# A change to a kernel

A Trainium2 kernel in Tile for eight cores. Each change is traced through the code before it is run; then its result is given, and at the end why.

## The inputs

From the reference program:

~~~python
kernel_name = 'mk_prb_d1_jaxref_r4_d640e3'
~~~

The reference program's inputs, by name, type and shape, before any split over the cores:

~~~text
L0_attn_hidden_states: bfloat16 [16, 512, 256]
L0_attn_up_w: bfloat16 [512, 256]
L0_attn_gate_w: bfloat16 [512, 256]
L0_attn_conv_w: bfloat16 [512, 4]
L0_attn_conv_b: bfloat16 [512]
L0_attn_q_w: bfloat16 [64, 512]
L0_attn_k_w: bfloat16 [64, 512]
L0_attn_g_w: bfloat16 [64, 512]
L0_attn_g_b: bfloat16 [64]
L0_attn_tau_w: bfloat16 [64, 512]
L0_attn_tau_b: bfloat16 [64]
L0_attn_ig_w1: bfloat16 [16, 512]
L0_attn_ig_w2: bfloat16 [512, 16]
L0_attn_ig_b2: bfloat16 [512]
L0_attn_residual_weight: bfloat16 [512]
L0_attn_norm_weight: bfloat16 [512]
L0_attn_down_w: bfloat16 [256, 512]
L0_ffn_w1_w: bfloat16 [1024, 256]
L0_ffn_w1_s: bfloat16 [1024]
L0_ffn_w2_w: bfloat16 [1024, 256]
L0_ffn_w2_s: bfloat16 [1024]
L0_ffn_h1_w: bfloat16 [1024, 1024]
L0_ffn_h1_s: bfloat16 [1024]
L0_ffn_h2_w: bfloat16 [1024, 1024]
L0_ffn_h2_s: bfloat16 [1024]
L0_ffn_w3_w: bfloat16 [256, 1024]
L0_ffn_w3_s: bfloat16 [256]
~~~

## The kernel

This version passes the check below.

~~~python
import numpy as np
import ml_dtypes
from concourse import mybir
from concourse.bass import AP
BF = mybir.dt.bfloat16
F = mybir.dt.float32
U8 = mybir.dt.uint8
AF = mybir.ActivationFunctionType
OP = mybir.AluOpType
ALL8 = ("core_a", "core_b", "hbm")
def input_shard_spec():
    return {
        "L0_attn_hidden_states": (ALL8, None, None),
        "L0_ffn_w1_w": (ALL8, None),
        "L0_ffn_w2_w": (ALL8, None),
        "L0_ffn_h1_w": (ALL8, None),
        "L0_ffn_h2_w": (ALL8, None),
        "L0_ffn_w3_w": (None, ALL8),
    }
LEVELS_FINE = (16, 8, 4, 2, 1)
def _masks():
    m = np.zeros((128, 6, 32), np.uint8)
    j = np.arange(32)[:, None]
    i = np.arange(32)[None, :]
    for n, h in enumerate(LEVELS_FINE):
        ok = (j // (2 * h) == i // (2 * h)) & (j % (2 * h) < h) & (i % (2 * h) >= h)
        m[:, n, :] = np.tile(ok, (4, 1))
    m[:, 5, :] = np.tile(j == i, (4, 1))
    return m
def kernel(tc, ins, outs):
    nc = tc.nc
    V, G, S, T = nc.vector, nc.gpsimd, nc.scalar, nc.tensor
    A = lambda n: ins["L0_attn_" + n]
    W = lambda n: ins["L0_ffn_" + n]
    import contextlib
    with contextlib.ExitStack() as es:
        p = es.enter_context(tc.sbuf_pool(name="main", bufs=1))
        wk = es.enter_context(tc.sbuf_pool(name="work", bufs=2))
        pp = es.enter_context(tc.psum_pool(name="psum", bufs=1))
        def mm():
            return pp.tile([128, 512], F, tag="mm", bufs=6, name="mm")
        def tp(shape, dt):
            return pp.tile(shape, dt, tag="tp", bufs=2, name="tp")
        EN = mybir.EngineType
        es.enter_context(tc.manual_schedule(engines={EN.Activation, EN.DVE, EN.PE, EN.Pool, EN.SP}))
        ident = p.tile([128, 128], BF, name="ident")
        x_sb = p.tile([128, 8, 256], BF, name="x_sb")
        xv = A("hidden_states").rearrange("b (t p) d -> p b t d", p=128)
        w12 = p.tile([128, 2, 256], BF, name="w12")
        upw = p.tile([128, 4, 256], BF, name="upw", tag="sh0")
        h1w = p.tile([128, 1024], BF, name="h1w", tag="sh1")
        qkgt = p.tile([128, 2, 512], BF, name="qkgt", tag="sh2")
        gatew = p.tile([128, 4, 256], BF, name="gatew", tag="downT")
        ig1w = p.tile([16, 512], BF, name="ig1w")
        ig2w = p.tile([128, 4, 16], BF, name="ig2w")
        h2w = p.tile([128, 1024], BF, name="h2w", tag="sh4")
        w3w = p.tile([128, 2, 128], BF, name="w3w")
        downw = p.tile([128, 2, 512], BF, name="downw", tag="sh5")
        cwb = p.tile([128, 4, 4], BF, name="cwb")
        msk = p.tile([128, 6, 32], U8, name="msk")
        NA, NB = 22, 30
        vrowA = p.tile([NA, 128], BF, name="vrowA")
        vrowB = p.tile([NB, 128], BF, name="vrowB")
        off, vsrc = {}, {}
        for vrow, grp in ((vrowA, (("cb", A("conv_b"), 4), ("s1", W("w1_s"), 8), ("s2", W("w2_s"), 8), ("s3", W("w3_s"), 2))),
                          (vrowB, (("sh1", W("h1_s"), 8), ("sh2", W("h2_s"), 8), ("igb", A("ig_b2"), 4),
                                   ("rw", A("residual_weight"), 4), ("nw", A("norm_weight"), 4)))):
            r0 = 0
            for nm, src, n in grp:
                off[nm] = (vrow is vrowB, r0)
                vsrc[nm] = (vrow[r0:r0 + n, :], src.rearrange("(t p) -> t p", p=128))
                r0 += n
        for nm in ("g_b", "tau_b"):
            off[nm] = (True, r0)
            vsrc[nm] = (vrowB[r0:r0 + 1, :].rearrange("o (b k) -> o b k", b=2), A(nm).rearrange("(o b k) -> o b k", o=1, b=1).to_broadcast([1, 2, 64]))
            r0 += 1
        col = lambda nm, i=0: vecs[off[nm][0]][:, off[nm][1] + i:off[nm][1] + i + 1]
        Q, Q2 = nc.sync.dma_start, nc.scalar.dma_start
        Q3 = nc.gpsimd.dma_start
        Q(out=x_sb[:, 0:2, :], in_=xv[:, 0, 0:2])
        Q2(out=ident[:], in_=nc.inline_tensor(np.eye(128, dtype=ml_dtypes.bfloat16), name="identity_c")[:, :])
        Q(out=w12[:, 0], in_=W("w1_w")[:, :])
        Q2(out=w12[:, 1], in_=W("w2_w")[:, :])
        Q(out=x_sb[:, 2:4, :], in_=xv[:, 0, 2:4])
        Q(out=upw[:], in_=A("up_w").rearrange("(t p) i -> p t i", p=128))
        Q(out=x_sb[:, 4:8, :], in_=xv[:, 1])
        Q(out=h1w[:], in_=W("h1_w")[:, :])
        for k in ("s1", "s2", "cb", "s3"):
            Q3(out=vsrc[k][0], in_=vsrc[k][1])
        Q(out=cwb[:], in_=A("conv_w").rearrange("(t p) w -> p t w", p=128))
        for k in ("sh1", "sh2", "igb", "rw", "nw", "g_b", "tau_b"):
            Q(out=vsrc[k][0], in_=vsrc[k][1])
        Q(out=h2w[:], in_=W("h2_w")[:, :])
        Q(out=w3w[:], in_=W("w3_w").rearrange("(t p) c -> p t c", p=128))
        for n, nm in enumerate(("q_w", "k_w", "g_w", "tau_w")):
            Q(out=qkgt[64 * (n % 2):64 * (n % 2) + 64, n // 2, :], in_=A(nm)[:, :])
        Q(out=ig1w[:], in_=A("ig_w1")[:, :])
        Q(out=ig2w[:], in_=A("ig_w2").rearrange("(t p) r -> p t r", p=128))
        Q(out=gatew[:], in_=A("gate_w").rearrange("(t p) i -> p t i", p=128))
        Q(out=downw[:], in_=A("down_w").rearrange("(t p) d -> p t d", p=128))
        Q(out=msk[:], in_=nc.inline_tensor(_masks(), name="level_masks_c")[:, :, :])
        epsc = p.tile([128, 1], F, name="epsc")
        zeros = p.tile([128, 512], BF, name="zeros", tag="ksq")
        V.memset(zeros[:], 0.0)
        V.memset(epsc[:], 1e-5)
        S.preload_act_table_set("natural_log_exp_and_others")
        mhalf = p.tile([128, 8], F, name="mhalf")
        V.memset(mhalf[:], -0.5)
        lnc = p.tile([128, 1], F, name="lnc")
        V.memset(lnc[:], float(8 * np.log(2.0)))
        ones1 = p.tile([128, 2], BF, name="ones1")
        V.memset(ones1[:], 1.0)
        onesf = p.tile([128, 1], F, name="onesf")
        V.memset(onesf[:], 1.0)
        xT = p.tile([128, 4, 2, 516], BF, name="xT", tag="r2")
        V.memset(xT[:, :, :, 0:4], 0.0)
        ones_bd = p.tile([128, 128], BF, name="ones_bd")
        V.memset(ones_bd[:], 0.0)
        V.memset(ones_bd[0:64, 0:64], 1.0)
        V.memset(ones_bd[64:128, 64:128], 1.0)
        igA = p.tile([128, 4, 32], BF, name="igA")
        V.memset(igA[:], 0.0)
        igB = p.tile([128, 4, 4, 32], BF, name="igB")
        V.memset(igB[:], 0.0)
        fd = p.tile([128, 2, 4, 32], BF, name="fd")
        AT = p.tile([128, 2, 4, 512], BF, name="AT")
        G.memset(fd[:], 0.0)
        for b in range(2):
            base = AT[:, b, 0, 0:128]
            (ps_, pn_), (is_, in_) = base.ap
            G.memset(AP(base.tensor, base.offset, [(ps_, pn_), (640, 4), (is_, in_)]), 0.0)
        st = p.tile([128, 8, 6], F, name="st")
        mv = p.tile([128, 8, 2], F, name="mv")
        rstd = p.tile([128, 8], F, name="rstd")
        xn = p.tile([128, 8, 256], BF, name="xn", tag="sh8")
        xnT = p.tile([128, 2, 1024], BF, name="xnT")
        mA = p.tile([128, 4, 128], BF, name="mA")
        mB = p.tile([128, 8, 128], BF, name="mB", tag="sh6")
        mC = p.tile([128, 10, 128], BF, name="mC", tag="sh7")
        eA = p.tile([128, 8, 4, 128], BF, name="eA", tag="r1")
        eB = p.tile([128, 8, 8, 128], BF, name="eB", tag="r0")
        eC = p.tile([128, 8, 10, 128], BF, name="eC")
        shT = p.tile([128, 4, 2, 512], BF, name="shT")
        sg = p.tile([128, 4, 2, 512], BF, name="sg")
        hA = p.tile([128, 8, 1024], BF, name="hA")
        hB = p.tile([128, 8, 1024], BF, name="hB")
        vecs = [p.tile([128, NA], F, name="vecA"), p.tile([128, NB], F, name="vecB")]
        cw = p.tile([128, 4, 4], F, name="cw")
        gbh = p.tile([128, 5], F, name="gbh")
        def transposed(src, name, idx, eng):
            out = p.tile([128, 2, 512], BF, name=name)
            ps = tp([128, 2, 4, 128], BF)
            for a in range(2):
                for c in range(4):
                    T.transpose(ps[:, a, c, :], idx(src, a, c), ident[:])
            eng(out[:], ps[:].rearrange("p a c d -> p a (c d)"))
            return out
        def warm(n):
            ps = mm()
            for _ in range(n):
                T.matmul(ps[:], lhsT=zeros[:, 0:128], rhs=zeros[:], start=True, stop=True)
        def stat(*tiles):
            for t in tiles:
                V.bn_stats(st[:, t, :], x_sb[:, t, :])
            for t in tiles:
                V.bn_aggr(mv[:, t, :], st[:, t, :])
        def rstd_of(b):
            sl = slice(4 * b, 4 * b + 4)
            S.activation(rstd[:, sl], mv[:, sl, 1], AF.Ln, bias=epsc[:, 0:1])
            S.activation(rstd[:, sl], rstd[:, sl], AF.Exp, scale=-0.5)
        def vec_of(i, vrow, n):
            ps = tp([128, n], BF)
            T.transpose(ps[:], vrow[:], ident[0:n, 0:n])
            V.tensor_copy(vecs[i][:], ps[:])
        def normed(*tiles, E=V):
            for t in tiles:
                E.tensor_scalar(xn[:, t, :], x_sb[:, t, :], mv[:, t, 0:1], rstd[:, t:t + 1], op0=OP.subtract, op1=OP.mult)
        def xnT_of(b, e0, e1):
            for kt, e in ((0, e0), (1, e1)):
                ps = tp([128, 4, 128], BF)
                for t in range(4):
                    T.transpose(ps[:, t, :], xn[:, 4 * b + t, kt * 128:kt * 128 + 128], ident[:])
                e(xnT[:, kt, 512 * b:512 * b + 512], ps[:].rearrange("p t c -> p (t c)"))
        def up(t, b, ev):
            ps = mm()
            for kt in range(2):
                T.matmul(ps[:], lhsT=upT[:, kt, t * 128:t * 128 + 128], rhs=xnT[:, kt, b * 512:b * 512 + 512], start=kt == 0, stop=kt == 1)
            ev(xT[:, t, b, 4:516], ps[:])
        def gate(t, b):
            ps = mm()
            for kt in range(2):
                T.matmul(ps[:], lhsT=gateT[:, kt, t * 128:t * 128 + 128], rhs=xnT[:, kt, b * 512:b * 512 + 512], start=kt == 0, stop=kt == 1)
            th = p.tile([128, 512], F, name="th", tag=f"th{(t + b) % 2}")
            S.activation(th[:], ps[:], AF.Tanh, scale=0.5)
            V.scalar_tensor_tensor(sg[:, t, b, :], th[:], 1.0, ps[:], op0=OP.add, op1=OP.mult)
        cvs = {}
        def conv(t, E, b0=0, b1=2):
            if t not in cvs:
                cvs[t] = wk.tile([128, 2, 512], BF, name=f"c0_{t}", bufs=1)
            c0 = cvs[t][:, b0:b1]
            c1 = p.tile([128, b1 - b0, 512], BF, name="c1", tag="th0" if E is V else "th1")
            if E is G:
                E.tensor_scalar(c0, xT[:, t, b0:b1, 1:513], cw[:, t, 0:1], col("cb", t), op0=OP.mult, op1=OP.add)
            else:
                S.activation(c0, xT[:, t, b0:b1, 1:513], AF.Identity, bias=col("cb", t), scale=cw[:, t, 0:1])
            yield
            for j in range(1, 4):
                E.tensor_scalar(c1[:], xT[:, t, b0:b1, 1 + j:513 + j], cw[:, t, j:j + 1], 0.0, op0=OP.mult, op1=OP.add)
                yield
                E.tensor_tensor(c0, c0, c1[:], op=OP.add)
                yield
        def conv_silu(t):
            S.activation(shT[:, t], cvs[t][:], AF.Silu)
        def l1(b, m):
            pa, pb = mm(), mm()
            for w, ps in ((0, pa), (1, pb)):
                for kt in range(2):
                    T.matmul(ps[:], lhsT=eA[:, m, 2 * w + kt, :], rhs=xnT[:, kt, b * 512:b * 512 + 512], start=kt == 0, stop=kt == 1)
            sil = wk.tile([128, 512], BF, name="sil", bufs=3)
            S.activation(sil[:], pa[:], AF.Silu, scale=col("s1", m))
            V.scalar_tensor_tensor(hA[:, m, b * 512:b * 512 + 512], pb[:], col("s2", m), sil[:], op0=OP.mult, op1=OP.mult)
        def take(gen, n):
            for _ in range(n):
                if next(gen, 0) == 0:
                    return
        with tc.collective(replica_groups=[list(range(8))], shared_outs=[eA[:], eB[:], eC[:]], sems=3) as cc:
            def share(i, e, m):
                n = cc.remote_dma_broadcast_einops(e[:], m[:], remote_sem=cc.sems[i], repeat="R p f g -> S p R f g")
                cc.wait_inc(cc.sems[i], n, acquire=[e[:]])
            warm(6)
            ps = tp([128, 4, 128], BF)
            for n in range(4):
                T.transpose(ps[:, n, :], w12[:, n // 2, (n % 2) * 128:(n % 2) * 128 + 128], ident[:])
            S.copy(mA[:], ps[:])
            share(0, eA, mA)
            warm(2)
            stat(0, 1, 2, 3)
            rstd_of(0)
            normed(0, 1)
            normed(3, E=G)
            normed(2)
            stat(4, 5, 6)
            upT = transposed(upw, "upT", lambda s, a, c: s[:, c, a * 128:a * 128 + 128], S.copy)
            warm(2)
            pB = pp.tile([128, 8, 128], BF, tag="mm", bufs=6, name="mm")
            for n in range(8):
                T.transpose(pB[:, n, :], h1w[:, n * 128:n * 128 + 128], ident[:])
            xnT_of(0, S.copy, V.tensor_copy)
            warm(2)
            S.copy(mB[:], pB[:])
            stat(7)
            rstd_of(1)
            normed(4, 5, 6, 7)
            up(2, 0, S.copy)
            up(0, 0, S.copy)
            vec_of(0, vrowA, NA)
            V.tensor_copy(cw[:], cwb[:])
            up(1, 0, V.tensor_copy)
            up(3, 0, V.tensor_copy)
            S.preload_act_table_set("silu_and_others")
            xnT_of(1, V.tensor_copy, V.tensor_copy)
            l1(0, 0)
            l1(0, 1)
            cA, cB, cC = conv(2, G), conv(0, V), conv(1, V)
            up(2, 1, V.tensor_copy)
            up(0, 1, S.copy)
            share(1, eB, mB)
            take(cA, 2)
            l1(0, 2)
            take(cB, 1)
            up(1, 1, S.copy)
            up(3, 1, S.copy)
            take(cB, 2)
            l1(0, 3)
            take(cB, 1)
            take(cA, 2)
            for n in range(2):
                G.tensor_scalar(w3w[:, n, :], w3w[:, n, :], col("s3", n), None, op0=OP.mult)
            ps = tp([128, 8, 128], BF)
            for n in range(8):
                T.transpose(ps[:, n, :], h2w[:, n * 128:n * 128 + 128], ident[:])
            S.copy(mC[:, 0:8], ps[:])
            take(cA, 2)
            l1(0, 4)
            take(cB, 1)
            l1(0, 5)
            take(cB, 1)
            take(cC, 1)
            l1(0, 6)
            take(cB, 1)
            l1(0, 7)
            take(cC, 1)
            ps = tp([128, 2, 128], BF)
            for n in range(2):
                T.transpose(ps[:, n, :], w3w[:, n, :], ident[:])
            S.copy(mC[:, 8:10], ps[:])
            share(2, eC, mC)
            take(cA, 1)
        cD, cE = conv(3, G, 1, 2), conv(3, V, 0, 1)
        take(cD, 7)
        for m in range(8):
            l1(1, m)
            if m < 5:
                take(cC, 1)
            if m == 1:
                conv_silu(0)
            if m == 2:
                V.tensor_copy(igB[:, :, :, 0:16], ig2w[:].unsqueeze(2).to_broadcast([128, 4, 4, 16]))
            if m == 3:
                wT = transposed(qkgt, "wT", lambda s, a, c: s[:, a, c * 128:c * 128 + 128], S.copy)
            if m == 4:
                ps = tp([128, 4, 16], BF)
                for c_i in range(4):
                    T.transpose(ps[:, c_i, :], ig1w[:, c_i * 128:c_i * 128 + 128], ident[0:16, 0:16])
                S.copy(igA[:, :, 0:16], ps[:])
                take(cE, 1)
            if m in (5, 6):
                take(cE, 1)
            if m == 5:
                conv_silu(1)
            if m == 6:
                ig2T = p.tile([128, 512], BF, name="ig2T", tag="mA")
                ps = tp([128, 4, 128], BF)
                for c_i in range(4):
                    T.transpose(ps[:, c_i, :], igB[:, c_i].rearrange("p g r -> p (g r)"), ident[:])
                S.copy(ig2T[:], ps[:].rearrange("p c d -> p (c d)"))
                vec_of(1, vrowB, NB)
        take(cE, 4)
        V.tensor_scalar(gbh[:, 0:1], col("tau_b"), 0.5, None, op0=OP.mult)
        V.tensor_scalar(gbh[:, 1:5], vecs[1][:, off["igb"][1]:off["igb"][1] + 4], 0.5, None, op0=OP.mult)
        conv_silu(2)
        conv_silu(3)
        S.preload_act_table(AF.Gelu)
        hC = hA
        outb = p.tile([128, 8, 256], BF, name="outb", tag="sh8")
        acc = p.tile([128, 8, 256], F, name="acc")
        queue = []
        def hidden_group(src, dst, e, snm, m, t0, t1):
            def mms():
                ps = mm()
                for k in range(8):
                    T.matmul(ps[:, 0:t1 - t0], lhsT=e[:, m, k, :], rhs=src[:, k, t0:t1], start=k == 0, stop=k == 7)
                return ps
            return mms, lambda ps: S.activation(dst[:, m, t0:t1], ps[:, 0:t1 - t0], AF.Gelu, scale=col(snm, m))
        def final_group(tt):
            def mms():
                ps = mm()
                for k in range(8):
                    T.matmul(ps[:, 0:256], lhsT=hC[:, k, tt * 128:tt * 128 + 128], rhs=eC[:, k, 8:10, :].rearrange("p a c -> p (a c)"), start=k == 0, stop=k == 7)
                return ps
            return mms, lambda ps: V.tensor_add(outb[:, tt, :], ps[:, 0:256], acc[:, tt, :])
        gath = [p.tile([128, 8, n, 256], BF, name=f"gath{i}", tag=f"r{i}") for i, n in enumerate((4, 2, 2))]
        ov = outs[0].rearrange("(r b) (t p) d -> p r b t d", p=128, b=2)
        ccs = []
        def send(i, dst, t0, t1):
            if not ccs:
                ccs.append(es.enter_context(tc.collective(replica_groups=[list(range(8))], shared_outs=[g_[:] for g_ in gath], sems=4)))
            cc = ccs[0]
            n = cc.remote_dma_broadcast_einops(dst, outb[:, t0:t1, :], remote_sem=cc.sems[i], repeat="R p f g -> S p R f g")
            cc.wait_inc(cc.sems[i], n, acquire=[dst])
            for tt in range(t0, t1):
                nc.sync.dma_start(out=ov[:, :, tt // 4, tt % 4, :], in_=dst[:, :, tt - t0, :])
        def sender(group, *a):
            mms, ev = group
            def ev2(ps):
                ev(ps)
                send(*a)
            return mms, ev2
        def h1g(b, m):
            return hidden_group(hA, hB, eB, "sh1", m, 512 * b, 512 * b + 512)
        def h2g(m, t0, t1):
            return hidden_group(hB, hC, eC, "sh2", m, t0, t1)
        queue += [h1g(0, m) for m in range(8)] + [h1g(1, m) for m in range(4)] + [h2g(m, 0, 512) for m in range(8)]
        queue += [final_group(0), final_group(1), final_group(2), sender(final_group(3), 0, gath[0][:], 0, 4)]
        queue += [h1g(1, m) for m in range(4, 8)] + [h2g(m, 512, 768) for m in range(8)] + [h2g(0, 768, 1024)]
        queue += [final_group(4), sender(final_group(5), 1, gath[1][:], 4, 6)]
        queue += [h2g(m, 768, 1024) for m in range(1, 8)]
        queue += [sender(final_group(6), 2, gath[2][:, :, 0:1, :], 6, 7), sender(final_group(7), 3, gath[2][:, :, 1:2, :], 7, 8)]
        held = []
        def ffn(n=1, hold=False):
            for _ in range(min(n, len(queue))):
                mms, ev = queue.pop(0)
                ps = mms()
                held.append((ev, ps))
                if not hold:
                    release()
        def release():
            while held:
                ev, ps = held.pop(0)
                ev(ps)
        vtok = p.tile([128, 8, 512], BF, name="vtok")
        vT = p.tile([128, 4, 2, 512], BF, name="vT", tag="vx")
        zs = []
        def z_of(b):
            ps = tp([128, 512], F)
            for g_ in range(4):
                T.matmul(ps[32 * g_:32 * g_ + 32, :], lhsT=igA[:, g_, :], rhs=xT[:, g_, b, 4:516], start=True, stop=True, tile_position=(0, 32 * g_))
            z = wk.tile([128, 512], BF, name="z")
            V.tensor_copy(z[:], ps[:])
            zs.append(z)
        def value(t):
            for b in range(2):
                ps = mm()
                T.matmul(ps[:], lhsT=ig2T[:, t * 128:t * 128 + 128], rhs=zs[b][:], start=True, stop=True)
                th = p.tile([128, 512], F, name="th", tag=f"th{(t + b) % 2}")
                S.activation(th[:], ps[:], AF.Tanh, bias=gbh[:, 1 + t:2 + t], scale=0.5)
                V.scalar_tensor_tensor(vT[:, t, b, :], th[:], 1.0, xT[:, t, b, 4:516], op0=OP.add, op1=OP.mult)
        def vtok_of(b, tt):
            ps = tp([128, 2, 4, 128], BF)
            for d in range(2):
                for t in range(4):
                    T.transpose(ps[:, d, t, :], vT[:, t, b, (tt + d) * 128:(tt + d) * 128 + 128], ident[:])
            S.copy(vtok[:, 4 * b + tt:4 * b + tt + 2, :], ps[:].rearrange("p d t c -> p d (t c)"))
        tau = p.tile([128, 512], F, name="tau", tag="sh0")
        u = p.tile([128, 512], F, name="u", tag="sh1")
        g = p.tile([128, 512], F, name="g", tag="sh3")
        lg = p.tile([128, 512], F, name="lg", tag="sh6")
        gt = p.tile([128, 512], F, name="gt", tag="sh4")
        c = p.tile([128, 512], F, name="c", tag="sh2")
        kf = p.tile([128, 512], F, name="kf", tag="sh7")
        nn = p.tile([128, 512], F, name="nn")
        ksq = p.tile([128, 512], BF, name="ksq", tag="ksq")
        qs = p.tile([128, 512], BF, name="qs")
        kn = p.tile([128, 512], BF, name="kn")
        def proj(n):
            ps = mm()
            for kt in (0, 1, 3, 2):
                for b in range(2):
                    T.matmul(ps[64 * b:64 * b + 64, :], lhsT=wT[:, n // 2, kt * 128 + (n % 2) * 64:kt * 128 + (n % 2) * 64 + 64],
                             rhs=shT[:, kt, b, :], start=kt == 0, stop=kt == 2)
            return ps
        ffn(2, hold=True)
        pk = proj(1)
        pt = proj(3)
        release()
        V.tensor_copy(kf[:], pk[:])
        S.square(ksq[:], pk[:])
        S.activation(tau[:], pt[:], AF.Tanh, bias=gbh[:, 0:1], scale=0.5)
        S.preload_act_table(AF.Softplus)
        pg = proj(2)
        S.activation(g[:], pg[:], AF.Softplus, bias=col("g_b"))
        S.preload_act_table_set("natural_log_exp_and_others")
        pn = tp([128, 512], F)
        T.matmul(pn[:], lhsT=ones_bd[:], rhs=ksq[:], start=True, stop=True)
        pq = proj(0)
        V.tensor_scalar(tau[:], tau[:], 0.5, 0.5, op0=OP.mult, op1=OP.add)
        V.tensor_scalar(nn[:], pn[:], 1e-24, None, op0=OP.max)
        z_of(0)
        V.tensor_scalar(qs[:], pq[:], 0.5 * 64 ** -0.5, None, op0=OP.mult)
        V.tensor_mul(gt[:], g[:], tau[:])
        V.tensor_tensor_scan(c[:], onesf[:].to_broadcast([128, 512]), gt[:], 0.0, op0=OP.mult, op1=OP.add)
        V.tensor_scalar(lg[:], g[:], 2.0 ** -63, None, op0=OP.max)
        nref = p.tile([128, 3], F, name="nref")
        cr = c[:].rearrange("p (n w) -> p n w", w=128)
        V.tensor_scalar(nref[:], cr[:, 0:3, 127], -1.0, None, op0=OP.mult)
        V.tensor_scalar(u[:], pg[:], col("g_b"), None, op0=OP.add)
        S.activation(nn[:], nn[:], AF.Ln, scale=65536.0)
        S.activation(lg[:], lg[:], AF.Ln)
        ffn(6, hold=True)
        V.tensor_tensor(lg[:], lg[:], u[:], op=OP.min)
        V.tensor_mul(lg[:], lg[:], tau[:])
        V.scalar_tensor_tensor(lg[:], nn[:], -0.5, lg[:], op0=OP.mult, op1=OP.add)
        FINE = (64, 32, 16, 8, 4, 2, 1)
        X = {}
        xt_ = p.tile([128, 2, 512], BF, name="x_big")
        X[256], X[128] = xt_[:, 0], xt_[:, 1]
        dd, dpair, xpair = {}, {}, {}
        for i in range(0, 7, 2):
            n = min(2, 7 - i)
            dt_ = wk.tile([128, n, 512], mybir.dt.float16, name=f"d{i}", tag=f"c0_{i // 2}", bufs=1)
            xt_ = p.tile([128, n, 512], BF, name=f"x{i}", **({"tag": ("upT", None, "gateT", None, "wT")[i]} if i < 6 else {}))
            for k in range(n):
                dd[FINE[i + k]], X[FINE[i + k]] = dt_[:, k], xt_[:, k]
            dpair[i], xpair[i] = dt_, xt_
        def split(a, h):
            return a.rearrange("p (n two h) -> p n two h", two=2, h=h)
        def diff(h, E):
            cv, dv = split(c[:], h), split(dd[h], h)
            ref = cv[:, :, 0, h - 1:h].to_broadcast([128, 256 // h, h])
            E.tensor_tensor(dv[:, :, 0, :], cv[:, :, 0, :], ref, op=OP.subtract)
            E.tensor_tensor(dv[:, :, 1, :], ref, cv[:, :, 1, :], op=OP.subtract)
        for h in (16, 8, 4, 2, 1):
            diff(h, G)
        for h in (64, 32):
            diff(h, V)
        pos = lambda h, n, r: (X[h][:, 2 * h * n:2 * h * n + h], X[h][:, 2 * h * n + h:2 * h * n + 2 * h], nref[:, r:r + 1], cr[:, r, 127:128])
        for h, n, r in ((256, 0, 1), (128, 0, 0), (128, 1, 2)):
            k_, q_, nr, rf = pos(h, n, r)
            o = 2 * h * n
            S.activation(k_, c[:, o:o + h], AF.Exp, bias=nr)
            S.activation(q_, c[:, o + h:o + 2 * h], AF.Exp, bias=rf, scale=-1.0)
        S.activation(lg[:], lg[:], AF.Exp, bias=lnc[:, 0:1])
        V.tensor_mul(kn[:], kf[:], lg[:])
        S.activation(xpair[2][:], dpair[2][:], AF.Exp)
        S.activation(xpair[0][:], dpair[0][:], AF.Exp)
        S.activation(xpair[4][:], dpair[4][:], AF.Exp)
        S.activation(xpair[6][:], dpair[6][:], AF.Exp)
        S.preload_act_table(AF.Gelu)
        def scale_x(h):
            xv_ = split(X[h], h)
            V.tensor_mul(xv_[:, :, 0, :], xv_[:, :, 0, :], split(kn[:], h)[:, :, 0, :])
            V.tensor_mul(xv_[:, :, 1, :], xv_[:, :, 1, :], split(qs[:], h)[:, :, 1, :])
        def lv():
            return [mm() for _ in range(2)]
        def score256():
            ps = lv()
            x_ = X[256]
            for J in range(2):
                for b in range(2):
                    T.matmul(ps[b][:, J * 256:J * 256 + 256], lhsT=x_[64 * b:64 * b + 64, J * 128:J * 128 + 128], rhs=x_[64 * b:64 * b + 64, 256:512], start=True, stop=True)
            for b in range(2):
                V.tensor_copy(AT[:, b, 0:2, 256:512], ps[b][:].rearrange("p (j i) -> p j i", j=2))
        def score128():
            ps = lv()
            x_ = X[128]
            for n in range(2):
                for b in range(2):
                    T.matmul(ps[b][:, n * 128:n * 128 + 128], lhsT=x_[64 * b:64 * b + 64, n * 256:n * 256 + 128],
                             rhs=x_[64 * b:64 * b + 64, n * 256 + 128:n * 256 + 256], start=True, stop=True)
            for b in range(2):
                base = AT[:, b, 0, 128:256]
                (ps_, pn_), (is_, in_) = base.ap
                V.tensor_copy(AP(base.tensor, base.offset, [(ps_, pn_), (1280, 2), (is_, in_)]), ps[b][:, 0:256].rearrange("p (j i) -> p j i", j=2))
        def dview(p0, p1, c0, w, b):
            base = AT[p0:p1, b, 0, c0:c0 + w]
            (ps_, pn_), (is_, in_) = base.ap
            return AP(base.tensor, base.offset, [(ps_, pn_), (640, 4), (is_, in_)])
        def fine(ps, o, L, R):
            for n in range(16):
                for b in range(2):
                    sl = slice(64 * b, 64 * b + 64)
                    po = 32 * (n % 4)
                    T.matmul(ps[b][po:po + 32, o + (n // 4) * 32:o + (n // 4) * 32 + 32], lhsT=L[sl, n * 32:n * 32 + 32],
                             rhs=R[sl, n * 32:n * 32 + 32], start=True, stop=True, tile_position=(64 * b, po))
        def fine_out(ps, o, n):
            for b in range(2):
                V.copy_predicated(fd[:, b], msk[:, n:n + 1, :].to_broadcast([128, 4, 32]),
                                  ps[b][:, o:o + 128].rearrange("p (j i) -> p j i", j=4))
        def score_mid():
            ps = lv()
            for n in range(4):
                for b in range(2):
                    sl = slice(64 * b, 64 * b + 64)
                    T.matmul(ps[b][0:64, n * 64:n * 64 + 64], lhsT=X[64][sl, n * 128:n * 128 + 64], rhs=X[64][sl, n * 128 + 64:n * 128 + 128], start=True, stop=True)
            for n in range(8):
                for b in range(2):
                    sl = slice(64 * b, 64 * b + 64)
                    po = 64 * (n % 2)
                    T.matmul(ps[b][po:po + 32, 256 + (n // 2) * 32:256 + (n // 2) * 32 + 32], lhsT=X[32][sl, n * 64:n * 64 + 32],
                             rhs=X[32][sl, n * 64 + 32:n * 64 + 64], start=True, stop=True, tile_position=(64 * b, po))
            fine(ps, 384, X[16], X[16])
            for b in range(2):
                V.tensor_copy(dview(0, 64, 64, 64, b), ps[b][0:64, 0:256].rearrange("p (j i) -> p j i", j=4))
                for gq in range(2):
                    V.tensor_copy(dview(64 * gq, 64 * gq + 32, 64 * gq + 32, 32, b), ps[b][64 * gq:64 * gq + 32, 256:384].rearrange("p (j i) -> p j i", j=4))
            fine_out(ps, 384, 0)
        def score_fine():
            ps = lv()
            for n, h in enumerate((8, 4, 2, 1)):
                fine(ps, 128 * n, X[h], X[h])
            for n in range(4):
                fine_out(ps, 128 * n, n + 1)
        def score_diag():
            ps = lv()
            fine(ps, 0, kn, qs)
            fine_out(ps, 0, 5)
            for gq in range(4):
                for b in range(2):
                    V.tensor_copy(dview(32 * gq, 32 * gq + 32, 32 * gq, 32, b), fd[32 * gq:32 * gq + 32, b])
        xg = p.tile([128, 4, 2, 512], BF, name="xg", tag="vx")
        rms = p.tile([128, 8], F, name="rms")
        downT = p.tile([128, 4, 256], BF, name="downT")
        xsqs = {}
        def down_weights():
            ps = tp([128, 4, 2, 128], BF)
            for c_i in range(4):
                for hh in range(2):
                    T.transpose(ps[:, c_i, hh, :], downw[:, hh, c_i * 128:c_i * 128 + 128], ident[:])
            for c_i in range(4):
                V.tensor_scalar(downT[:, c_i, :], ps[:, c_i].rearrange("p h d -> p (h d)"), col("nw", c_i), None, op0=OP.mult)
        def attend(b, t):
            ps = mm()
            for J in range(4):
                T.matmul(ps[:, J * 128:512], lhsT=vtok[:, 4 * b + J, t * 128:t * 128 + 128], rhs=AT[:, b, J, J * 128:512], start=J == 0, stop=J == 3)
            og = wk.tile([128, 512], BF, name="og")
            V.scalar_tensor_tensor(og[:], shT[:, t, b, :], col("rw", t), ps[:], op0=OP.mult, op1=OP.add)
            V.tensor_mul(xg[:, t, b, :], og[:], sg[:, t, b, :])
            xsqs[b, t] = wk.tile([128, 512], BF, name=f"xsq{t}", bufs=1)
            V.tensor_mul(xsqs[b, t][:], xg[:, t, b, :], xg[:, t, b, :])
        def rms_of(b):
            ps = tp([128, 4], F)
            for tt in range(4):
                for t in range(4):
                    T.matmul(ps[:, tt:tt + 1], lhsT=xsqs[b, t][:, tt * 128:tt * 128 + 128], rhs=ones1[:, 0:1], start=t == 0, stop=t == 3)
            sl = slice(4 * b, 4 * b + 4)
            V.tensor_scalar(rms[:, sl], ps[:], 1.0 / 512, 4e-5, op0=OP.mult, op1=OP.add)
            G.tensor_tensor(rms[:, sl], rms[:, sl], mhalf[:, 0:4], op=OP.pow)
        def down(b, tt):
            ps = tp([128, 256], F)
            for t in range(4):
                T.matmul(ps[:], lhsT=xg[:, t, b, tt * 128:tt * 128 + 128], rhs=downT[:, t, :], start=t == 0, stop=t == 3)
            i = 4 * b + tt
            V.scalar_tensor_tensor(acc[:, i, :], ps[:], rms[:, i:i + 1], x_sb[:, i, :], op0=OP.mult, op1=OP.add)
        scale_x(256)
        scale_x(128)
        release()
        z_of(1)
        ffn()
        score256()
        for h in (64, 32, 16):
            scale_x(h)
        ffn()
        score128()
        value(0)
        ffn()
        score_mid()
        value(1)
        ffn()
        for h in (8, 4, 2, 1):
            scale_x(h)
        value(2)
        ffn()
        score_fine()
        value(3)
        gateT = transposed(gatew, "gateT", lambda s, a, c: s[:, c, a * 128:a * 128 + 128], S.copy)
        ffn()
        score_diag()
        gate(0, 0)
        vtok_of(0, 0)
        vtok_of(0, 2)
        ffn()
        gate(1, 0)
        vtok_of(1, 0)
        vtok_of(1, 2)
        ffn()
        attend(0, 0)
        gate(2, 0)
        ffn()
        attend(0, 1)
        gate(3, 0)
        down_weights()
        ffn()
        attend(0, 2)
        attend(0, 3)
        ffn()
        gate(0, 1)
        rms_of(0)
        while len(queue) > 28:
            ffn()
        for tt in range(4):
            down(0, tt)
        ffn(2)
        for t in range(4):
            attend(1, t)
            if t < 3:
                gate(t + 1, 1)
            ffn()
        ffn()
        rms_of(1)
        ffn()
        for tt in range(4):
            down(1, tt)
            ffn()
        ffn(99)
~~~

## The check

Each version is built for the chip and then run in the instruction-level simulator with its race detector on. The run must end, and the outputs must be finite and agree with the reference within bounds. A version can fail by a data race, a semaphore race, a deadlock, NaN or inf, wrong values, a read of memory that it has not written, or a refusal by the build. The simulator fills memory that was never written with NaN and refuses most reads of bytes that still belong to an earlier tile. Tile gives a tile its slot at its first write; tiles of one tag take their slots in the order in which the code first writes them, while other ready work may be reordered; a deadlock over slots is found when the kernel is built. The race detector takes semaphore waits and drains, with what follows from them, as order. Queue order serves between TensorE's matmuls and transposes, except in the row-tile case below; on another engine it does not order a compute instruction's write after an earlier compute instruction's read, whatever the distance. It also counts as data races, when nothing orders them, two engines on one PSUM bank and 32-partition quadrant, reads included; two matmuls from different row tiles of one tiling mode into one bank and quadrant; and two Pool instructions in which different Q7 cores both read or both write the same 16 partitions, the cores being counted from each operand's start partition. A wait on an engine's compute instruction covers its earlier compute instructions. Most reads of SBUF or PSUM bytes last written under another tensor's name are refused, padding included.

## Change 1, to the kernel above

~~~diff
--- before.py
+++ after.py
@@ -2,6 +2,7 @@
 import ml_dtypes
 from concourse import mybir
 from concourse.bass import AP
+from concourse.libnrt import PhysicalAddress, get_dma_mask_from_physical, logical_to_physical_core_id
 BF = mybir.dt.bfloat16
 F = mybir.dt.float32
 U8 = mybir.dt.uint8
@@ -356,10 +357,18 @@
             if not ccs:
                 ccs.append(es.enter_context(tc.collective(replica_groups=[list(range(8))], shared_outs=[g_[:] for g_ in gath], sems=4)))
             cc = ccs[0]
-            n = cc.remote_dma_broadcast_einops(dst, outb[:, t0:t1, :], remote_sem=cc.sems[i], repeat="R p f g -> S p R f g")
-            cc.wait_inc(cc.sems[i], n, acquire=[dst])
-            for tt in range(t0, t1):
-                nc.sync.dma_start(out=ov[:, :, tt // 4, tt % 4, :], in_=dst[:, :, tt - t0, :])
+            for arm in tc.SwitchCoreId([EN.Pool, EN.SP], n=128):
+                rank = arm.logical % 8
+                root = logical_to_physical_core_id(arm.logical - rank, arm.node_id_4)
+                pa = PhysicalAddress.from_phys(root)
+                mask = get_dma_mask_from_physical(arm.pa.phys, root)
+                two = [e for e in range(16) if mask >> e & 1][:2]
+                cc.remote_dma(dst[:, rank], outb[:, t0:t1, :], remote_sem=cc.sems[i], pid=pa.pnc, routing_id=pa.rid,
+                              dma_engine_mask=sum(1 << e for e in two))
+                if rank == 0:
+                    cc.wait_inc(cc.sems[i], 16, acquire=[dst])
+                    for tt in range(t0, t1):
+                        nc.sync.dma_start(out=ov[:, :, tt // 4, tt % 4, :], in_=dst[:, :, tt - t0, :])
         def sender(group, *a):
             mms, ev = group
             def ev2(ps):
~~~

### Trace

1. Hunks in the diff's order.
   - Import hunk: adds `PhysicalAddress`, `get_dma_mask_from_physical` and `logical_to_physical_core_id`. No buffer is touched.
   - `send` hunk, removed: the broadcast of `outb[:, t0:t1, :]` into `dst` on all eight cores, a wait for the returned `n`, and the output DMAs on every core.
   - `send` hunk, added: a switch over core ids on Pool and SP with n=128. Each arm sends `outb[:, t0:t1, :]` to `dst[:, rank]` on one root core, over at most two DMA engines, with `cc.sems[i]` as remote semaphore. Only arms with `rank == 0` wait for 16 and store to `ov`.
   - No pool tag, PSUM bank or tile size changes. `gath[0..2]` stay on tags r0, r1 and r2.

2. Names. `EN = mybir.EngineType` is bound near the top of `kernel`, before `send` is traced. `tc`, `ccs`, `ov` and `outb` are as before. The signatures of `SwitchCoreId`, `remote_dma` and the imported helpers are not printed, so their legality cannot be formed from these lines. The loop variable `arm` shadows nothing. The inner `e` is local to the list comprehension and the generator, so no kernel name changes.

3. Addresses, by hand.
   - Logical 0: rank 0, root is the physical id of logical 0, and the destination is its own `dst[:, 0]`.
   - Logical 5: rank 5, `arm.logical - rank` = 0, same root, destination `dst[:, 5]`.
   - Logical 7: destination `dst[:, 7]`.
   - Logical 13: rank 5, root from logical 8, hence the next group of eight. The last arm, 127, has rank 7 and root from logical 120.
   - The eight live cores write eight different r indices of one root buffer, so the landing places are disjoint.

4. Shapes for the four sends.
   - i=0: `dst` is `gath[0][:]`, [128, 8, 4, 256]. `dst[:, rank]` is [128, 4, 256], and `outb[:, 0:4, :]` is [128, 4, 256].
   - i=1: [128, 2, 256] on both sides.
   - i=2: `gath[2][:, :, 0:1, :]` indexed by rank gives [128, 1, 256], against `outb[:, 6:7, :]`.
   - i=3: the 1:2 slice, against `outb[:, 7:8, :]`.
   - Both ends are SBUF and bf16. Dim 0 is the 128 partitions and the last dim is contiguous, so the partition rule for DMA is kept.

5. Order within `rank`. `dst[:, :, tt - t0, :]` on the root therefore has r = rank. The first store, i=0 and tt=0, writes `ov[:, :, 0, 0, :]` from `dst[:, :, 0, :]`. The last, i=3 and tt=7, writes `ov[:, :, 1, 3, :]` from index 0 of the 1:2 slice. The mapping to r, b and t is unchanged.

6. Does 16 mean all the data? The Trainium skill's DMA page says that each participating engine's last descriptor is a strongly ordered +1, landing after that engine's data. With two engines per sender, eight senders give 8 × 2 = 16, and the wait asks for 16. No subset of seven senders can reach it, since they give 14. The wait then covers all eight shares, the root's own included.
   The page adds that an HWDGE issuer writes the remaining 16 − k of a count at once. If that padding went to the remote semaphore, one sender would fill 16 alone and the wait would be early. The choice of exactly two engines and a threshold of 16 fits the unpadded count. The lines of `remote_dma` that decide it are left out.

7. Could the mask hold fewer than two bits? `[:2]` takes the lowest two set bits of the mask for the pair (this core, root). A pair with one bit would give 15 or fewer increments and a hang. The mask's values are not printed. Eight destinations over sixteen engines would give two each, so nothing printed shows a shortfall.

8. Semaphore reuse. The calls use `cc.sems[0]`, `[1]`, `[2]` and `[3]`, one each, with `sems=4`. Each gathers one set of 16 on the root and has one wait there. On ranks 1 to 7 these semaphores receive no increments and have no wait. The four `send` calls never share a semaphore, and each wait asks for the whole 16 that the eight senders add to one, so the warning about DMAs in flight on one semaphore does not bite.

9. Is the landing buffer free on the root? `gath[0]` takes tag r0, which `eB` held, read by h1 matmuls. The queue puts `h1g(1, 4..7)` after the first sender, so those matmuls are traced after send 0. Does send 0 then overwrite `eB`, or wait for a release that comes later?
   The tag string is `f"r{i}"`: `gath[0]` is r0 = `eB`, `gath[1]` is r1 = `eA`, `gath[2]` is r2 = `xT`. The collective is entered at the first send with all three `gath` as shared outs, exactly as before, and that line is kept. The release of `eB` is still between that entry and the peers' writes, through the collective's readiness; matmul issue does not depend on the stores. What changes is that Pool and SP now enter a switch. The remaining `h1g(1, ...)` run on PE with Gelu on ScalarE, neither of them in the switch's engine list.

10. Deadlock through Pool. Pool owes `rms_of(1)`'s pow, needed by `down(1, ...)` and so by sends 1 to 3. `rms_of(1)` is traced before `down(1, 0)`. Where send 0 holds Pool for a landing buffer or for the root's wait, the things awaited are PE, ScalarE and DVE work plus peers' send 0. The data of peers' send 0 is batch 0 only (`acc` 0 to 3, through `rms_of(0)`, already traced). In the root arm its own `remote_dma` precedes its wait, so the root is not waiting on an unsent share. No cycle is visible.

11. Source lifetime. `outb` has its own columns per send: 0:4, 4:6, 6:7 and 7:8. Later `final_group` calls write other columns, so no pending remote read meets a write. `outb` shares tag sh8 with `xn`, as before.

12. Store order on the root. Each store is on SP and reads `dst` after `wait_inc(..., acquire=[dst])`, which names the whole gathered view. The four sends' stores go to disjoint (b, t) pairs of `ov`. Two unordered writes to one output address do not occur.

13. Ranks 1 to 7. Their arms hold no store, and no other line writes `outs[0]`. Each of these cores ends with its own `outs[0]` unwritten, if outputs are kept per core. If the check reads all eight copies, seven hold the NaN fill. If it takes the output from the first core, the result is whole. The kernel declares `input_shard_spec` and nothing about outputs, and the printed lines do not say which copy is compared. The deciding line is left out. The earlier replication shows that eight identical copies are accepted, not that they are required.

14. Code size. There are four switches of 128 arms, each with one remote DMA and, in 16 of them, up to four stores. It is large, but nothing printed limits it.

15. Weighing. Inside the printed code the data path is consistent: disjoint slots, 8 × 2 = 16 increments, one semaphore per send, unchanged output mapping. The riskiest new access is the root's store from `dst`, closed by `cc.wait_inc(cc.sems[i], 16, acquire=[dst])`. The open point is step 13, NaN in the outputs of cores 1 to 7; behind it come a padded remote increment and a builder refusal. None is shown by a printed line, so the forecast is a narrow pass, with NaN as the leading alternative.

Verdict before the run: it passes the check (chance of passing: 52 in 100).

### Result

The version passed the check.

## Why change 1 passed

A near version read memory that it had not written, or went out of bounds:

~~~text
concourse.bass_interp.WorkerFailure: Worker process crashed during simulation: 2 (exit code 1), 3 (exit code 1), 4 (exit code 1), 5 (exit code 1), 6 (exit code 1), 8 (exit code 1)
Worker 2 raised RuntimeError: Attempt to read data for sbuf tensor gath0_581 (id: 83) accessed memory that's potentially conflicting with
- eB_189 (line 142, id: 43)
(The other workers' errors are in this exception's `raised`, and on stderr.)
~~~

From that version to this one:

~~~diff
--- before.py
+++ after.py
@@ -358,5 +358,5 @@
                 ccs.append(es.enter_context(tc.collective(replica_groups=[list(range(8))], shared_outs=[g_[:] for g_ in gath], sems=4)))
             cc = ccs[0]
-            for arm in tc.SwitchCoreId([EN.Pool], n=128):
+            for arm in tc.SwitchCoreId([EN.Pool, EN.SP], n=128):
                 rank = arm.logical % 8
                 root = logical_to_physical_core_id(arm.logical - rank, arm.node_id_4)
@@ -368,6 +368,6 @@
                 if rank == 0:
                     cc.wait_inc(cc.sems[i], 16, acquire=[dst])
-            for tt in range(t0, t1):
-                nc.sync.dma_start(out=ov[:, :, tt // 4, tt % 4, :], in_=dst[:, :, tt - t0, :])
+                    for tt in range(t0, t1):
+                        nc.sync.dma_start(out=ov[:, :, tt // 4, tt % 4, :], in_=dst[:, :, tt - t0, :])
         def sender(group, *a):
             mms, ev = group
~~~

The place where this could most easily break is the landing buffer on cores 1 to 7. Only the root's `gath` is written now: every arm sends to `pid=pa.pnc` of the group's root, into `dst[:, rank]`. On the other seven cores nothing lands, so any read of `dst` there would meet the bytes of the tag's previous tile.

The line that keeps it right is the store's position: `nc.sync.dma_start(out=ov[...], in_=dst[:, :, tt - t0, :])` stands inside `if rank == 0:`, and the switch includes `EN.SP` so that SP can branch to it.

The near version ran the stores after the switch, on every core. A read after the join waits for the largest count that any arm announced, and the join pads the other arms up to it, so on ranks 1 to 7 the stores did not hang: they went ahead with nothing landed. Its message names `gath0` conflicting with `eB`, the two tiles of tag r0, on worker 2, and lists workers 2, 3, 4, 5, 6 and 8 as crashed, all plausibly non-root cores. The rule comes from the message and the check: most reads of bytes that still belong to an earlier tile are refused, this store's among them.

On the root, the store reads `dst` under `acquire=[dst]`, so it waits for 16. Each engine in `two` adds one, so eight senders with two engines each give 16; the mask's values are not printed, but the pass with a wait for 16 fits that count. `cc.wait_inc` holds no engine here; the later accesses to `dst` wait.

On a chip. No chip run of this version is shown, and a pass in the simulator leaves that open.

The trace in hindsight. The forecast was right. Steps 6 and 12 decided it: 8 × 2 = 16, and stores behind `acquire=[dst]`. Step 1's "on every core" was right about the removed stores, but no step asked what a store on ranks 1 to 7 would read; step 13 saw only their absence.
Step 10 is false in "the root's wait" holding Pool: the declaration executes nothing and holds no engine.
Step 8 is false in saying that the semaphores on ranks 1 to 7 "receive no increments": no sender adds to them, but the join pads those arms up to the root's 16. Its one slot per send stands.
Steps 6, 7, 13 and 14 rested on lines left out. The pass settles them for this check: no early fill to 16, no shortfall in the mask, the other cores' outputs not required, the switch accepted. The suspected NaN in seven outputs is not a fault here.

To carry over. When a broadcast becomes a gather to one core, check that every read of the landing buffer, including output stores after the switch, moves into the receiving core's arm, and that the senders' increments sum to the awaited count.
